# A change to a kernel

A Trainium2 kernel in raw Bass for eight cores. Each change is traced through the code before it is run; then its result is given, and at the end why.

## The inputs

From the reference program:

~~~python
kernel_name = 'mk_decoder_preln_d2_seqx_r4_8ad909'
~~~

The reference program's inputs, by name, type and shape, before any split over the cores:

~~~text
x: float32 [16, 128, 256]
ctx_1024: float32 [16, 128, 256]
mask_S2_ff1: float32 [128]
mask_BxS2_bk0: bool [16, 128]
L0_attn_Wq: float32 [256, 256]
L0_attn_Wk: float32 [256, 256]
L0_attn_Wv: float32 [256, 256]
L0_attn_Wo: float32 [256, 256]
L0_attn_bo: float32 [256]
L0_attn_rel_emb: float32 [17]
L0_xattn_Wq: float32 [256, 256]
L0_xattn_bq: float32 [256]
L0_xattn_Wk: float32 [256, 256]
L0_xattn_bk: float32 [256]
L0_xattn_Wv: float32 [256, 256]
L0_xattn_bv: float32 [256]
L0_xattn_Wo: float32 [256, 256]
L0_xattn_bo: float32 [256]
L0_ffn_gate_w: float32 [16, 256]
L0_ffn_w_gate_up: float32 [16, 256, 256]
L0_ffn_w_down: float32 [16, 128, 256]
L0_ffn_shared_w_gate: float32 [704, 256]
L0_ffn_shared_w_up: float32 [704, 256]
L0_ffn_shared_w_down: float32 [256, 704]
L0_ffn_shared_gate_w: float32 [1, 256]
L1_attn_Wq: float32 [256, 256]
L1_attn_Wk: float32 [256, 256]
L1_attn_Wv: float32 [512, 256]
L1_attn_Wg: float32 [512, 256]
L1_attn_Wgk1: float32 [32, 256]
L1_attn_Wgk2: float32 [256, 32]
L1_attn_bgk2: float32 [256]
L1_attn_Wout: float32 [256, 512]
L1_attn_rms_w: float32 [128]
L1_xattn_Wq: float32 [256, 256]
L1_xattn_bq: float32 [256]
L1_xattn_Wk: float32 [256, 256]
L1_xattn_bk: float32 [256]
L1_xattn_Wo: float32 [256, 256]
L1_xattn_bo: float32 [256]
L1_ffn_weight: float32 [256, 256]
L1_ffn_alpha: float32 [1]
L1_ffn_bias: float32 [256]
~~~

## The kernel

This version passes the check below. Parts that the changes do not touch are left out, as marked.

~~~python
from contextlib import ExitStack
import numpy as np
import concourse.bass as bass
from concourse import mybir
F32 = mybir.dt.float32
F32R = mybir.dt.float32r
I32 = mybir.dt.int32
U8 = mybir.dt.uint8
ALU = mybir.AluOpType
ACT = mybir.ActivationFunctionType
AX = mybir.AxisListType.X
NCORES = 8
# ... lines 13 to 18 left out
HD = D // H0
# ... lines 20 to 26 left out
VW = HD + 1
# ... lines 28 to 50 left out
N_CONST = _lay(CONST_AT, (("ident", P), ("quad", HC // 2), ("par", 2), ("means", 2 * P), ("trim", P), ("tri16", NE * NE), ("ones", P)))
# ... lines 52 to 64 left out
x_q_ps x_q km x_s_ps x_sum x_sum_low x_max x_max_low x_shift_low x_exp x_exp_low x_pT_ps x_pT x_o_ps x_inv x_part x_ctx0 x_ctx1 x_cT_ps x_cT x_out_ps
# ... lines 66 to 78 left out
def build(nc, A, out):
    with ExitStack() as ctx:
        def sb(name, shape, dt=F32):
            return ctx.enter_context(nc.sbuf_tensor("on_chip_" + name, shape, dt))
        S = {n: ctx.enter_context(nc.semaphore(n)) for n in SEMS}
        PS = ctx.enter_context(nc.psum_tensor("PS", [P, 8, 512], F32))
        X = sb("X", [P, T, D])
# ... lines 86 to 123 left out
        ident, quad, par, means, trim, ones = (const_of(n) for n in ("ident", "quad", "par", "means", "trim", "ones"))
# ... lines 125 to 138 left out
        va = sb("va", [P, T, H0, VW])
# ... lines 140 to 144 left out
        vx = sb("vx", [P, T, H0, VW])
        vlow = [sb(f"vlow{n}", [P, T, H0 // n, n * VW]) for n in (2, 4)]
        mx = sb("mx", [P, T, H0, 3])
# ... lines 148 to 211 left out
        L_A, L_X, L_E, L_G, L_M, L_F = range(LAYERS)
# ... lines 213 to 242 left out
        def ln_ps(layer, t):
            bank = own(t) if layer == L_X else (6 if layer == L_E else 4) + t
            return PS[:, bank, 0:D]
        def own(t):
            return 4 * t
        S_BANK = (1, 2, 7)
        PT_BANK = (5, 6)
        O_BANK = ((0, 3), (4, 3))
# ... lines 251 to 261 left out
        GQ = 4
        NQ = H0 // GQ
        def scores_of(n, level):
            at = {1: 0, 2: GQ * LV[1], 0: GQ * (LV[1] + LV[2])}[level]
            return sc2[n % 3][:, at:at + GQ * LV[level]].rearrange("p (h k) -> p h k", h=GQ)
        def pairs(t, q):
            n = t * NQ + q
            return 2 * n, 2 * n + 1
        @block.sync
        def _(sp):
# ... lines 272 to 290 left out
            sp.wait_ge(S["x_s_ps"], T * NQ)
# ... lines 292 to 308 left out
        def _(gp):
# ... lines 310 to 324 left out
            gp.affine_select(ident, zeros, [[-1, P]], ALU.not_equal, 1.0, base=0, channel_multiplier=1)\
# ... lines 326 to 330 left out
            gp.memset(va[:, :, :, HD:VW], 1.0).then_inc(S["filled"], 1)
            gp.memset(vx[:, :, :, HD:VW], 0.75).then_inc(S["filled"], 1)
# ... lines 333 to 346 left out
            def x_sum_low(t, q):
                n = t * NQ + q
                pair = scores_of(n, 1).rearrange("p h (k a) -> p h k a", a=2)
                gp.wait_ge(S["x_sum"], n + 1)
                gp.tensor_tensor(scores_of(n, 2), pair[:, :, :, 0], pair[:, :, :, 1], ALU.add)\
# ... lines 352 to 359 left out
            def x_shift_low(t, q):
                n = t * NQ + q
                for lv in (1, 2):
# ... lines 363 to 365 left out
                    gp.tensor_tensor(s, s, over(mx[:, t, GQ * q:GQ * (q + 1), lv], 2, LV[lv]), ALU.subtract)\
# ... lines 367 to 445 left out
        def _(act):
# ... lines 447 to 498 left out
            def x_exp(t, q):
                n = t * NQ + q
                act.wait_ge(S["x_max"], n + 1)
                for i in range(GQ):
                    k = act.activation(scores_of(n, 0)[:, i, :], PS[:, S_BANK[n % 3], i * P:(i + 1) * P], ACT.Exp,
                                       bias=mx[:, t, GQ * q + i, 0:1])
                k.then_inc(S["x_exp"], 1)
            def x_exp_low(t, q):
                n = t * NQ + q
# ... lines 508 to 661 left out
                act.wait_ge(S["g_z_ps"], t + 1)
                for c in range(DC):
                    k = act.activation(g_t1[t][:, c, :], PS[:, 2 + t, c * P:(c + 1) * P], ACT.Abs,
                                       bias=col("l_bgk", c), scale=1.0)
                k.then_inc(S["g_abs"], 1)
            def g_exp(t):
                act.wait_ge(S["g_abs"], t + 1)
                act.activation(g_t1[t], g_t1[t], ACT.Exp, scale=-1.0).then_inc(S["g_exp"], 1)
            def g_ln(t):
                act.wait_ge(S["g_exp"], t + 1)
                act.activation(g_t1[t], g_t1[t], ACT.Ln, bias=1.0).then_inc(S["g_ln"], 1)
            def g_values(t):
                act.wait_ge(S["g_v_ps"], t + 1)
                act.activation(g_v[t], PS[:, 4 + t, :], ACT.Copy).then_inc(S["g_v"], 1)
            def g_eq(t):
                act.wait_ge(S["g_dq"], t + 1)
                act.activation(g_zb[t], g_zb[t], ACT.Exp, scale=1.0 / GATE_NORM).then_inc(S["g_eq"], 1)
            def g_ek(t):
                act.wait_ge(S[f"g_dk{t}"], 1)
                act.activation(g_kx[t], g_kx[t], ACT.Exp, scale=1.0 / GATE_NORM).then_inc(S["g_ek"], 1)
            def g_silu(t):
                act.wait_ge(S["g_g_ps"], t + 1)
                act.activation(g_gate[t], PS[:, t, :], ACT.Silu).then_inc(S["g_gate"], 1)
            def g_squares(t):
                for n in range(2):
                    act.wait_ge(S["g_o_ps"], 2 * t + n + 1)
                    if n:
                        act.wait_ge(S["g_y"], 2 * t + 1)
                    act.activation(g_sq[t][:, 2 * n:2 * n + 2], turned(t, n).rearrange("p (h t) -> p h t", h=2),
                                   ACT.Square).then_inc(S["g_sq"], 1)
            def m_keys():
                act.wait_ge(S["m_kq_ps"], 1)
                act.activation(m_kq.rearrange("p c t k -> p (c t k)"), PS[:, 3, :], ACT.Copy, scale=-1.0)\
                    .then_inc(S["m_kq"], 1)
            def m_exp(t):
                act.wait_ge(S["m_low"], t + 1)
                act.activation(m_e[t], m_s[t], ACT.Exp, bias=m_low[:, t:t + 1], scale=-1.0,
                               accum_out=m_sum[:, t:t + 1]).then_inc(S["m_exp"], 1)
            def m_turned(t):
                act.wait_ge(S["m_pT_ps"], t + 1)
                act.activation(m_pT[t], PS[:, 4 + t, P:2 * P], ACT.Copy).then_inc(S["m_pT"], 1)
            exp_ln_table()
            copy_T(L_G,0)
            copy_T(L_G,1)
            m_keys()
            g_gk1(0)
            g_gk1(1)
            g_abs(0)
            g_exp(0)
            g_ln(0)
            g_qks(0)
            g_abs(1)
            g_exp(1)
            g_ek(0)
            g_ln(1)
            g_eq(0)
            g_eq(1)
            g_qks(1)
            g_ek(1)
            g_values(0)
            g_silu(0)
            g_values(1)
            g_squares(0)
            g_silu(1)
            g_squares(1)
            copy_T(L_M,0)
            exp_ln_table()
            copy_T(L_M,1)
            m_exp(0)
            m_exp(1)
            m_turned(0)
            m_turned(1)
            copy_T(L_F,0)
            copy_T(L_F,1)
        @block.tensor
        def _(pe):
            def product(ps, lhsT, rhs, chunks=DC):
                for c in range(chunks):
                    m = pe.matmul(ps, lhsT(c), rhs(c), start=(c == 0), stop=(c == chunks - 1))
                return m
# ... lines 742 to 747 stand in the diff
                    pe.wait_ge(S["x_pT"], 2 * T * NQ)
                for c in range(DC):
                    m = pe.transpose(ln_ps(layer, t)[:, c * P:(c + 1) * P], xn[:, t, c * P:(c + 1) * P], ident)
                m.then_inc(S["ln_T_ps"], 1)
            def a_q(t):
                pe.wait_ge(S["ln_T"], nth(L_A, t))
                pe.wait_ge(S["ld_aw"], DMA)
                for oc in range(DC):
                    m = product(PS[:, 6 + t, oc * P:(oc + 1) * P],
                                lambda c: a_wq[:, c, oc * P:(oc + 1) * P], lambda c: xnT[:, c, t, :])
                m.then_inc(S["a_q_ps"], 1)
            def a_k(t):
                pe.wait_ge(S["ln_T"], nth(L_A, t))
                pe.wait_ge(S["ld_aw"], DMA)
                for oc in range(DC):
                    m = product(PS[:, 4 + t, oc * P:(oc + 1) * P],
                                lambda c: a_wk[:, c, oc * P:(oc + 1) * P], lambda c: xnT[:, c, t, :])
                m.then_inc(S["a_k_ps"], 1)
            def a_values(t):
                pe.wait_ge(S["a_kh"], t + 1)
                pe.wait_ge(S["ld_aw2"], DMA)
                product(PS[:, 4 + t, D:2 * D], lambda c: xnT[:, c, t, :], lambda c: a_wv[:, c, :])\
                    .then_inc(S["a_v_ps"], 1)
            def a_scores(t):
                pe.wait_ge(S["masks"], 3)
                if t:
                    pe.wait_ge(S["a_v"], 2)
                    pe.wait_ge(S["a_qT"], 2)
                for r in range(PAIRS):
                    pe.matmul(a_bank(t, r), ident_r, hide4.rearrange("p h k -> p (h k)"), start=True, stop=False)
                pe.wait_ge(S["a_qT"], t + 1)
                pe.wait_ge(S["a_kh"], t + 1)
                for c in range(DC):
                    for r in range(PAIRS):
                        m = pe.matmul(a_bank(t, r)[:, c * 2 * P:(c + 1) * 2 * P], a_qT[of_pair(r), t, c, :],
                                      a_km[of_pair(r), t, c].rearrange("p h k -> p (h k)"), start=False,
                                      stop=(c == DC - 1))
                m.then_inc(S["a_s_ps"], 1)
            def a_turn(t, g):
                pe.wait_ge(S["a_exp"], t * 4 + g + 1)
                pe.wait_ge(S["a_top"], t * 4 + (3 if g < 2 else 4))
                for h in range(4 * g, 4 * g + 4):
                    m = pe.transpose(a_bank(t, g)[:, (h % 4) * P:(h % 4 + 1) * P], sc[:, t, h, :], ident)
                m.then_inc(S["a_pT_ps"], 1)
            def a_av(t, g):
                if g == 0:
                    pe.wait_ge(S["a_v"], t + 1)
                    pe.wait_ge(S["filled"], 3)
                pe.wait_ge(S["a_pT"], t * 4 + g + 1)
                for h in range(4 * g, 4 * g + 4):
                    m = pe.matmul(PS[:, own(t), h * VW:(h + 1) * VW], pT[:, g, (h % 4) * P:(h % 4 + 1) * P], va[:, t, h, :],
                                  start=True, stop=True)
                m.then_inc(S["a_o_ps"], 1)
            def a_ctx_T(t):
                pe.wait_ge(S["a_ctx"], t + 1)
                for c in range(DC):
                    m = pe.transpose(PS[:, own(t), c * P:(c + 1) * P], cx[:, t, c * P:(c + 1) * P], ident)
                m.then_inc(S["a_cT_ps"], 1)
            def a_out(t):
                pe.wait_ge(S["a_cT"], t + 1)
                product(PS[:, own(t), D:2 * D], lambda c: cxT[:, t, c, :], lambda c: a_wo[:, c, :])\
                    .then_inc(S["a_out_ps"], 1)
            def keys_of_context(w, bank, done):
                for oc in range(DC):
                    m = product(PS[:, bank, oc * D:(oc + 1) * D], lambda c: w[:, c, oc * P:(oc + 1) * P],
                                lambda c: ctxT[:, c, :, :].rearrange("p t k -> p (t k)"))
                m.then_inc(S[done], 1)
            def x_k():
                pe.wait_ge(S["ld_ctx"], DMA)
                pe.wait_ge(S["ld_xw"], DMA)
                pe.wait_ge(S["a_pT"], 2)
                keys_of_context(x_wk, 1, "x_k_ps")
            def x_v():
                pe.wait_ge(S["ld_ctx"], DMA)
                pe.wait_ge(S["ld_xw"], DMA)
                pe.wait_ge(S["a_pT"], 3)
                for t in range(T):
                    m = product(PS[:, 2, t * D:(t + 1) * D], lambda c: ctxT[:, c, t, :], lambda c: x_wv[:, c, :])
                m.then_inc(S["x_v_ps"], 1)
            def x_v_low():
                pe.wait_ge(S["x_k"], 1)
                pe.wait_ge(S["x_v"], 1)
                pe.wait_ge(S["a_pT"], 4)
                pe.wait_ge(S["ld_const2"], DMA)
                for n in range(2):
                    for t in range(T):
                        m = pe.matmul(PS[:, VL_BANK[n], t * D:(t + 1) * D].rearrange("p (h d) -> p h d", h=H0),
                                      means[:, n * P:(n + 1) * P], vx[:, t, :, 0:HD], start=True, stop=True)
                m.then_inc(S["x_vl_ps"], 1)
            def m_k():
                pe.wait_ge(S["ld_m"], DMA)
                pe.wait_ge(S["x_pT"], 2 * T * NQ - 1)
                keys_of_context(m_wk, 5, "m_k_ps")
            def m_values():
                pe.wait_ge(S["ld_m"], DMA)
                pe.wait_ge(S["x_exp"], T * NQ)
                for t in range(T):
                    m = product(PS[:, 2, t * D:(t + 1) * D], lambda c: ctxT[:, c, t, :], lambda c: m_wo[:, c, :])
                m.then_inc(S["m_v_ps"], 1)
            def x_q(t):
                pe.wait_ge(S["ln_T"], nth(L_X, t))
                for oc in range(DC):
                    m = product(PS[:, own(t), D + oc * P:D + (oc + 1) * P],
                                lambda c: x_wq[:, c, oc * P:(oc + 1) * P], lambda c: xnT[:, c, t, :])
                m.then_inc(S["x_q_ps"], 1)
            def x_scores(t, c):
                n = t * NQ + 2 * c
                pe.wait_ge(S["x_q"], t + 1)
                pe.wait_ge(S["km"], t * DC + c + 1)
# ... lines 857 to 863 stand in the diff
                for half in range(2):
                    lanes = slice(half * P // 2, (half + 1) * P // 2)
                    pe.matmul(PS[:, S_BANK[(n + half) % 3], :], xq[lanes, t, c, :],
                              km[lanes, t, c].rearrange("p h k -> p (h k)"), start=True, stop=True)\
                        .then_inc(S["x_s_ps"], 1)
            def x_turn(t, q, j):
                n = t * NQ + q
                m = pairs(t, q)[j]
                bank = PT_BANK[m % 2]
                pe.wait_ge(S["x_exp"], n + 1)
                pe.wait_ge(S["x_exp_low"], 2 * n + 2)
                if m < 2:
                    pe.wait_ge(S["a_pT"], 4 + bank % 4 + 1)
                else:
                    pe.wait_ge(S["x_pT"], m - 1)
                turns = [scores_of(n, 0)[:, 2 * j, :], scores_of(n, 0)[:, 2 * j + 1, :],
                         scores_of(n, 1)[:, 2 * j:2 * j + 2].rearrange("p h k -> p (h k)"),
                         scores_of(n, 2).rearrange("p h k -> p (h k)")]
                for i, probs in enumerate(turns[0:4 if j == 0 else 3]):
                    k = pe.transpose(PS[:, bank, i * P:(i + 1) * P], probs, ident)
                k.then_inc(S["x_pT_ps"], 1)
            def x_av(t, q, j):
                m = pairs(t, q)[j]
                bank = O_BANK[t][q // 2]
                if q == 0 and j == 0:
                    pe.wait_ge(S["x_v"], 1)
                    pe.wait_ge(S["x_vl"], 1)
                    pe.wait_ge(S["x_q"], t + 1)
                    pe.wait_ge(S["a_pT"], 2 * 4)
                if t and q == 2 and j == 0:
                    pe.wait_ge(S["x_part"], 2)
                pe.wait_ge(S["x_pT"], m + 1)
                h = GQ * q + 2 * j
                first = h % (H0 // 2)
                products = [(0, first, vx[:, t, h, :]), (0, first + 1, vx[:, t, h + 1, :]),
                            (1, first, vlow[0][:, t, h // 2, :]), (2, first, vlow[1][:, t, q, :])]
                for i, (level, head, values) in enumerate(products[0:4 if j == 0 else 3]):
                    o = (level * H0 // 2 + head) * VW
                    k = pe.matmul(PS[:, bank, o:o + VW * max(1, 2 * level)], pT2[:, m % 4, i * P:(i + 1) * P], values,
                                  start=True, stop=True)
                k.then_inc(S["x_o_ps"], 1)
            def x_ctx_T(t):
                pe.wait_ge(S[f"x_ctx{t}"], (4, 2)[t])
                for c in range(DC):
                    m = pe.transpose(PS[:, own(t), c * P:(c + 1) * P], cx[:, t, c * P:(c + 1) * P], ident)
                m.then_inc(S["x_cT_ps"], 1)
            def x_out(t):
                pe.wait_ge(S["x_cT"], t + 1)
                product(PS[:, own(t), D:2 * D], lambda c: cxT[:, t, c, :], lambda c: x_wo[:, c, :])\
                    .then_inc(S["x_out_ps"], 1)
            pe.wait_ge(S["filled"], 1)
            keep_warm(16, 0, xq[:, 0, 0, :])
            pe.wait_ge(S["masks"], 1)
            for t in range(T):
                ln_T(L_A, t)
            keep_warm(4, 0, xq[:, 0, 0, :])
            a_q(0)
            a_k(0)
            a_k(1)
            a_scores(0)
            a_values(0)
            a_values(1)
            a_q(1)
            a_turn(0,0)
            a_scores(1)
            a_av(0,0)
            a_turn(0,1)
            a_turn(0,2)
            a_turn(0,3)
            a_av(0,1)
            a_av(0,2)
            a_av(0,3)
            x_k()
            a_ctx_T(0)
            x_v()
            a_out(0)
            a_turn(1,0)
            a_turn(1,1)
            a_turn(1,2)
            x_v_low()
            ln_T(L_X,0)
            x_q(0)
            a_av(1,0)
# ... lines 947 to 962 stand in the diff
            x_scores(1,0)
            x_turn(0,2,0)
            x_av(0,1,0)
            x_turn(0,2,1)
            x_av(0,1,1)
            x_turn(0,3,0)
            x_av(0,2,0)
            x_turn(0,3,1)
            x_scores(1,1)
            x_turn(1,0,0)
            x_av(0,2,1)
            x_turn(1,0,1)
            x_av(0,3,0)
            x_av(0,3,1)
            x_turn(1,1,0)
            x_turn(1,1,1)
            x_av(1,0,0)
            x_av(1,0,1)
            x_turn(1,2,0)
            x_turn(1,2,1)
            x_av(1,1,0)
            x_ctx_T(0)
            x_av(1,1,1)
            x_av(1,2,0)
            x_out(0)
            x_turn(1,3,0)
            x_turn(1,3,1)
            x_av(1,2,1)
            x_av(1,3,0)
            x_av(1,3,1)
            m_k()
            x_ctx_T(1)
            ln_T(L_E,0)
            x_out(1)
            m_values()
            ln_T(L_E,1)
            keep_warm(6)
            def gate_up(b):
                n = rows_of(b)
                pe.wait_ge(S["w_low"], b + 1)
                if b == 0:
                    pe.wait_ge(S["e_xhigh"], T)
                if b >= NU:
                    pe.wait_ge(S["hh"], b - NU + 1)
                elif b == 2:
                    pe.wait_ge(S["m_v"], 1)
                halves = ((wgu_high, x_high), (wgu_low, x_high), (wgu_high, x_low))
                steps = [(w, x, c) for w, x in halves for c in range(DC)]
                for g in range(2) if n > FE // 2 else (slice(0, 2),):
                    for i, (w, x, c) in enumerate(steps):
                        if b == 0 and x is x_low and c == 0:
                            pe.wait_ge(S["e_xlow"], T)
                        ps = PS[0:n, b % NU, g * D:(g + 1) * D] if n > FE // 2 else PS[0:2 * n, b % NU, 0:T * P]
                        m = pe.matmul(ps, half_of(w[b % NW], b)[:, g, c, :], x[:, c, :, :].rearrange("p t k -> p (t k)"),
                                      start=(i == 0), stop=(i == len(steps) - 1))
                m.then_inc(S["gu_ps"], 1)
            def down_sum(b, t):
                e = b - NS
                return PS[:, 6 + t, 0:D] if plain(b) else PS[:, 4 + e % 2, t * D:(t + 1) * D]
            def plain_down(b):
                n = rows_of(b)
                pe.wait_ge(S["hh"], b + 1)
                if b >= NS:
                    pe.wait_ge(S["acc"], 1)
                for t in range(T):
                    m = pe.matmul(down_sum(b, t), hh[0:n, b % NH, t * P:(t + 1) * P], down_of(b),
                                  start=(b == 0 or b >= NS), stop=(b >= NS - 1))
                m.then_inc(S["d_ps"], 1)
            def down(b):
                e = b - NS
                pe.wait_ge(S["dn_low"], e + 1)
                pe.wait_ge(S["hh_low"], e + 1)
                if e >= 2:
                    pe.wait_ge(S["acc"], e)
                halves = ((hh_high, wdn_high), (hh_high, wdn_low), (hh_low, wdn_high))
                for t in range(T):
                    for i, (h, w) in enumerate(halves):
                        m = pe.matmul(down_sum(b, t), h[:, b % NW, t * P:(t + 1) * P], w[:, e % NDN],
                                      start=(i == 0), stop=(i == len(halves) - 1))
                m.then_inc(S["d_ps"], 1)
# ... lines 1043 to 1108 left out
                m.then_inc(S["g_a_ps"], 1)
            def g_attend(t):
                pe.wait_ge(S["g_at"], t + 1)
                pe.wait_ge(S["g_v"], t + 1)
                pe.wait_ge(S["g_min"], t + 1)
                for h in range(H1):
                    m = pe.matmul(turned(t, h // 2)[:, (h % 2) * P:(h % 2 + 1) * P], g_v[t][:, h * P:(h + 1) * P],
                                  g_at[t][:, h % 2, h // 2, :], start=True, stop=True)
                    if h % 2:
                        m.then_inc(S["g_o_ps"], 1)
            def g_sum(t):
                pe.wait_ge(S["g_sq"], 2 * t + 2)
                for h in range(H1):
                    m = pe.matmul(PS[:, 4 + t, 2 * D - H1 + h:2 * D - H1 + h + 1], g_sq[t][:, h, :], ones[:, 0:1], start=True,
                                  stop=True)
                m.then_inc(S["g_ss_ps"], 1)
            def g_out(t, n):
                pe.wait_ge(S["g_wo"], 1)
                pe.wait_ge(S["g_y"], 2 * t + 2 - n)
                if n == 0:
                    pe.wait_ge(S["g_sq"], 2 * t + 2)
                for h in (2 * n, 2 * n + 1):
                    m = pe.matmul(PS[:, (0 if n else 6) + t, (h % 2) * D:(h % 2 + 1) * D],
                                  g_gate[t][:, h * P:(h + 1) * P], l_wo[:, h, :], start=True, stop=True)
                m.then_inc(S["g_out_ps"], 1)
            def m_fold():
                pe.wait_ge(S["m_k"], 1)
                for oc in range(DC):
                    m = product(PS[:, 3, oc * D:(oc + 1) * D], lambda c: m_wq[:, c, oc * P:(oc + 1) * P],
                                lambda c: mkT[:, c].rearrange("p t k -> p (t k)"))
                m.then_inc(S["m_kq_ps"], 1)
            def m_bias():
                pe.wait_ge(S["m_hide"], 2)
                product(PS[:, 2, 0:D], lambda c: m_nbq[:, c, :], lambda c: mkT[:, c].rearrange("p t k -> p (t k)"))\
                    .then_inc(S["m_kb_ps"], 1)
            def m_scores(t):
                pe.wait_ge(S["m_kq"], 1)
                pe.wait_ge(S["ln_T"], nth(L_M, t))
                product(PS[:, 2 + t, 0:P], lambda c: xnT[:, c, t, :], lambda c: m_kq[:, c, t, :])\
                    .then_inc(S["m_s_ps"], 1)
            def m_turn(t):
                pe.wait_ge(S["m_exp"], t + 1)
                pe.transpose(PS[:, 4 + t, P:2 * P], m_e[t], ident).then_inc(S["m_pT_ps"], 1)
            def m_attend(t):
                pe.wait_ge(S["m_v"], 1)
                pe.wait_ge(S["m_pT"], t + 1)
                pe.matmul(PS[:, 6 + t, D:2 * D], m_pT[t], m_v[:, t, :], start=True, stop=True).then_inc(S["m_o_ps"], 1)
            def f_out(t):
                pe.wait_ge(S["w_step"], 5)
                pe.wait_ge(S["ln_T"], nth(L_F, t))
                product(PS[:, 2 + t, 0:D], lambda c: xnT[:, c, t, :], lambda c: f_w[:, c, :]).then_inc(S["f_out_ps"], 1)
            def gap_warm(n):
                pe.wait_ge(S["acc"], NE - 1)
                keep_warm(n, 5)
            m_bias()
            m_fold()
            gap_warm(5)
            ln_T(L_G,0)
            gap_warm(4)
            ln_T(L_G,1)
            g_gk1(0)
            g_qks(0)
            g_z(0)
            g_gk1(1)
            g_qks(1)
            g_z(1)
            g_values(0)
            g_values(1)
            g_gates(0)
            g_gates(1)
            g_scores(0)
            g_scores(1)
            g_attend(0)
            keep_warm(0)
            g_attend(1)
            g_sum(0)
            g_out(0,1)
            g_out(0,0)
            g_sum(1)
            g_out(1,1)
# ... lines 1189 to 1194 stand in the diff
            m_turn(0)
            m_turn(1)
            m_attend(0)
            m_attend(1)
            keep_warm(1)
            keep_warm(2)
            keep_warm(1)
            keep_warm(0)
            ln_T(L_F,0)
            ln_T(L_F,1)
            f_out(0)
            f_out(1)
            keep_warm(2)
        @block.vector
        def _(dv):
            def ln_stats(layer, t):
                i = nth(layer, t) - 1
                if layer:
                    dv.wait_ge(S["x_done"], nth(layer - 1, t))
                dv.bn_stats(ln_st[:, i, :], X[:, t]).then_inc(S["ln_stats"], 1)
                dv.wait_ge(S["ln_stats"], i + 1)
                dv.bn_aggr(ln_mv[:, i, :], ln_st[:, i, :]).then_inc(S["ln_aggr"], 1)
                dv.wait_ge(S["ln_aggr"], i + 1)
                dv.tensor_scalar(ln_var[:, i:i + 1], ln_mv[:, i, 1:2], EPS, None, ALU.add).then_inc(S["ln_var"], 1)
            def ln_apply(layer, t):
                i = nth(layer, t) - 1
                dv.wait_ge(S["ln_rstd"], i + 1)
                dv.tensor_scalar(xn[:, t], X[:, t], ln_mv[:, i, 0:1], ln_rs[:, i:i + 1], ALU.subtract, ALU.mult)\
                    .then_inc(S["ln_xn"], 1)
            def norm(layer):
                for t in range(T):
                    ln_stats(layer, t)
                for t in range(T):
                    ln_apply(layer, t)
            def a_split(t):
                dv.wait_ge(S["ld_const"], 2 * DMA)
                dv.wait_ge(S["a_k_ps"], t + 1)
                dv.tensor_tensor(a_km[:, t], over(two(PS[:, 4 + t, 0:D]), 2, 2), over(over(par, 1, DC), 3, P), ALU.mult)\
                    .then_inc(S["a_kh"], 1)
            def a_lowest(t, g):
                dv.wait_ge(S["a_s_ps"], t + 1)
                dv.wait_ge(S["rel"], 1)
                for h in range(4 * g, 4 * g + 4):
                    k = dv.tensor_tensor_reduce(sc[:, t, h, :], a_score(t, h), nA[:, :], 1.0, -BIG, ALU.mult, ALU.max,
                                                top[:, t, h:h + 1])
                k.then_inc(S["a_top"], 1)
                if not by_pool(t, g):
                    dv.wait_ge(S["a_top"], t * 4 + g + 1)
                    dv.tensor_scalar(low[:, t, 4 * g:4 * g + 4], top[:, t, 4 * g:4 * g + 4], -float(HD) ** -0.5, None,
                                     ALU.mult).then_inc(S["a_low"], 1)
            def a_norm(t):
                dv.wait_ge(S["a_o_ps"], (t + 1) * 4)
                o = PS[:, own(t), 0:H0 * VW].rearrange("p (h d) -> p h d", h=H0)
                dv.reciprocal(o_inv[:, t].unsqueeze(2), o[:, :, HD:VW]).then_inc(S["a_inv"], 1)
                dv.wait_ge(S["a_inv"], t + 1)
                dv.tensor_tensor(cx[:, t].rearrange("p (h d) -> p h d", h=H0), o[:, :, 0:HD],
                                 over(o_inv[:, t], 2, HD), ALU.mult).then_inc(S["a_ctx"], 1)
            def a_add(t):
                dv.wait_ge(S["a_out_ps"], t + 1)
                dv.wait_ge(S["biased"], t + 1)
                dv.tensor_tensor(X[:, t], PS[:, own(t), D:2 * D], X[:, t], ALU.add).then_inc(S["x_done"], 1)
            def x_values():
                dv.wait_ge(S["filled"], 4)
                dv.wait_ge(S["vlow_filled"], 8)
                dv.wait_ge(S["ld_rows"], DMA)
                dv.wait_ge(S["x_v_ps"], 1)
                for t in range(T):
                    k = dv.tensor_tensor(vx[:, t, :, 0:HD], heads(PS[:, 2, t * D:(t + 1) * D]), heads(row("x_bv")),
                                         ALU.add)
                k.then_inc(S["x_v"], 1)
            def heads(ap):
                return ap.rearrange("p (h d) -> p h d", h=H0)
            def x_values_low():
                dv.wait_ge(S["vlow_filled"], 8)
                dv.wait_ge(S["x_vl_ps"], 1)
                for n, v in enumerate(vlow):
                    heads_at_once = 2 * (n + 1)
                    w = P // heads_at_once
                    means_of = PS[:, VL_BANK[n], :].rearrange("p (t g i d) -> p t g i d", t=T, g=H0 // heads_at_once,
                                                         i=heads_at_once)
                    for i in range(heads_at_once):
                        k = dv.tensor_copy(v[i * w:(i + 1) * w, :, :, i * VW:i * VW + HD],
                                           means_of[i * w:(i + 1) * w, :, :, i])
                k.then_inc(S["x_vl"], 1)
            def x_gate():
                dv.wait_ge(S["x_sig"], 2)
                dv.tensor_scalar(col("x_sm"), col("x_sm"), 1.0, None, ALU.add).then_inc(S["x_sigmoid"], 1)
                dv.wait_ge(S["x_sigmoid"], 1)
                dv.reciprocal(col("x_sm"), col("x_sm")).then_inc(S["x_sigmoid"], 1)
# ... lines 1284 to 1301 stand in the diff
                dv.wait_ge(S["x_sum"], n + 1)
                dv.tensor_reduce(best[:, :, 1], scores_of(n, 1), AX, ALU.max).then_inc(S["x_max_low"], 1)
                dv.wait_ge(S["x_sum_low"], n + 1)
                dv.tensor_reduce(best[:, :, 2], scores_of(n, 2), AX, ALU.max).then_inc(S["x_max_low"], 1)
            def x_norm(t, half):
                dv.wait_ge(S["x_o_ps"], 2 * (t * NQ + 2 * half + 2))
                n = 2 * t + half + 1
                o = PS[:, O_BANK[t][half], 0:8 * 3 * VW].rearrange("p (l h d) -> p h l d", h=8, l=3)
                dv.reciprocal(o2_inv[:, half].unsqueeze(3), o[:, :, :, HD:VW]).then_inc(S["x_inv"], 1)
                dv.wait_ge(S["x_inv"], n)
                if t:
                    dv.wait_ge(S["x_ctx0"], 2 * half + 2)
                dv.tensor_tensor(o2_part[:, half], o[:, :, :, 0:HD], over(o2_inv[:, half], 3, HD), ALU.mult)\
                    .then_inc(S["x_part"], 1)
                if t == 0:
                    return
                dv.wait_ge(S["x_part"], n)
                dv.tensor_reduce(cx[:, t, half * P:(half + 1) * P].rearrange("p (h d) -> p h d", h=8),
                                 o2_part[:, half].rearrange("p h l d -> p h d l"), AX, ALU.add)\
                    .then_inc(S["x_ctx1"], 1)
            def x_add(t):
                dv.wait_ge(S["x_out_ps"], t + 1)
                dv.wait_ge(S["biased"], T + t + 1)
                dv.scalar_tensor_tensor(out=X[:, t], in0=PS[:, own(t), D:2 * D], scalar=col("x_sm"), in1=X[:, t],
                                        op0=ALU.mult, op1=ALU.add).then_inc(S["x_done"], 1)
            for v in vlow:
                dv.memset(v[:, :, :, :], 0.0).then_inc(S["vlow_filled"], 1)
            dv.wait_ge(S["vlow_filled"], 2)
            for n, v in zip((2, 4), vlow):
                for i in range(n):
                    rows_at = slice(i * P // n, (i + 1) * P // n)
                    dv.memset(v[rows_at, :, :, i * VW + HD:(i + 1) * VW], 3.0).then_inc(S["vlow_filled"], 1)
            dv.wait_ge(S["ld_x"], DMA)
            norm(L_A)
            def e_x_low(t):
                dv.wait_ge(S["e_xhigh"], t + 1)
                dv.tensor_tensor(x_low[:, :, t, :], two(ln_ps(L_E, t)), x_high.bitcast(F32)[:, :, t, :], ALU.subtract)\
                    .then_inc(S["e_xlow"], 1)
            a_split(0)
            a_split(1)
            a_lowest(0,0)
            a_lowest(0,1)
            a_lowest(0,2)
            a_lowest(0,3)
            a_lowest(1,0)
            a_lowest(1,1)
            a_lowest(1,2)
            a_lowest(1,3)
            a_norm(0)
            x_values()
            a_add(0)
            ln_stats(L_X,0)
# ... lines 1354 to 1387 stand in the diff
            x_add(0)
            ln_stats(L_E,0)
            x_norm(1,1)
            ln_apply(L_E,0)
            x_add(1)
            ln_stats(L_E,1)
            e_x_low(0)
            ln_apply(L_E,1)
            e_x_low(1)
            def route():
                dv.wait_ge(S["logits"], 1)
                dv.tensor_reduce(l1[:, :], lg[:, :, 0:NE], AX, ALU.max).then_inc(S["top1"], 1)
                dv.wait_ge(S["top1"], 1)
                dv.tensor_tensor(lg_exp[:, :, :], lg[:, :, 0:NE], over(l1[:, :], 2, NE), ALU.subtract)\
                    .then_inc(S["shift_l"], 1)
                yield
                for t in range(T):
                    li, lj = over(lg[:, t, 0:NE], 2, NE), over(lg[:, t, 0:NE], 1, NE)
                    dv.tensor_tensor(cmp[:, t], lj, li, ALU.is_gt)
                    dv.tensor_tensor(cmq[:, t], lj, li, ALU.is_equal).then_inc(S["ranked"], 1)
                    yield
                dv.wait_ge(S["ranked"], T)
                for t in range(T):
                    k = dv.tensor_tensor(cmq[:, t], cmq[:, t], tri16, ALU.mult)
                k.then_inc(S["ranked"], 1)
                yield
                dv.wait_ge(S["ranked"], T + 1)
                dv.tensor_tensor(cmp.rearrange("p a b c -> p (a b c)"), cmp.rearrange("p a b c -> p (a b c)"),
                                 cmq.rearrange("p a b c -> p (a b c)"), ALU.add).then_inc(S["ranked"], 1)
                yield
                dv.wait_ge(S["ranked"], T + 2)
                dv.tensor_reduce(rank[:, :, :], cmp, AX, ALU.add).then_inc(S["ranked"], 1)
                yield
                dv.wait_ge(S["ranked"], T + 3)
                dv.wait_ge(S["exp_l"], 1)
                dv.scalar_tensor_tensor(out=comb[:, :, 0:NE], in0=rank[:, :, :], scalar=2.0, in1=lg_exp[:, :, :],
                                        op0=ALU.is_lt, op1=ALU.mult).then_inc(S["selected"], 1)
                dv.wait_ge(S["expg"], 1)
                dv.tensor_scalar(comb[:, :, NE:NE + 1], comb[:, :, NE:NE + 1], 1.0, None, ALU.add)\
                    .then_inc(S["selected"], 1)
                dv.wait_ge(S["selected"], 1)
                dv.tensor_reduce(wsum[:, :], comb[:, :, 0:NE], AX, ALU.add).then_inc(S["selected"], 1)
                dv.wait_ge(S["selected"], 2)
                dv.reciprocal(comb[:, :, NE:NE + 1], comb[:, :, NE:NE + 1]).then_inc(S["comb"], 1)
                yield
                dv.wait_ge(S["selected"], 3)
                dv.reciprocal(wsum[:, :], wsum[:, :]).then_inc(S["selected"], 1)
                dv.wait_ge(S["selected"], 4)
                dv.tensor_tensor(comb[:, :, 0:NE], comb[:, :, 0:NE], over(wsum[:, :], 2, NE), ALU.mult)\
                    .then_inc(S["comb"], 1)
                yield
            def ternary_step():
                dv.wait_ge(S["ld_m"], DMA)
                dv.tensor_reduce(f_stat[:, 0:1], f_w.rearrange("p c n -> p (c n)"), AX, ALU.add,
                                 apply_absolute_value=True).then_inc(S["w_tot"], 1)
            def ternary_limits():
                dv.wait_ge(S["w_mean"], 1)
                dv.tensor_scalar(f_stat[:, 1:2], PS[:, 5, 0:1], 1.0 / (D * D), 0.7, ALU.mult, ALU.mult)\
                    .then_inc(S["w_step"], 1)
                dv.wait_ge(S["w_step"], 1)
                dv.tensor_scalar(f_stat[:, 2:3], f_stat[:, 1:2], -1.0, None, ALU.mult).then_inc(S["w_step"], 1)
            def ternary():
                fw, flt = f_w.rearrange("p c n -> p (c n)"), x_wq.rearrange("p c n -> p (c n)")
                dv.wait_ge(S["w_step"], 2)
                dv.tensor_scalar(flt, fw, f_stat[:, 2:3], None, ALU.is_lt).then_inc(S["w_step"], 1)
                dv.wait_ge(S["w_step"], 3)
                dv.scalar_tensor_tensor(out=fw, in0=fw, scalar=f_stat[:, 1:2], in1=flt, op0=ALU.is_gt,
                                        op1=ALU.subtract).then_inc(S["w_step"], 1)
                dv.wait_ge(S["w_step"], 4)
                dv.tensor_scalar(fw, fw, col("f_alpha"), None, ALU.mult).then_inc(S["w_step"], 1)
            def prepare():
                dv.wait_ge(S["ld_gla"], 6 * DMA)
                dv.tensor_scalar(l_wo[:, :, :], l_wo[:, :, :], col("l_rms"), None, ALU.mult).then_inc(S["g_wo"], 1)
                yield
                dv.tensor_scalar(m_hide.rearrange("p t k -> p (t k)"), pad4[:, :].bitcast(U8), BIG, None, ALU.mult)\
                    .then_inc(S["m_hide"], 1)
                for c in range(DC):
                    k = dv.tensor_scalar(m_nbq[:, c, :], ones, col("m_bq", c), -1.0, ALU.mult, ALU.mult)
                k.then_inc(S["m_hide"], 1)
                yield
# ... lines 1468 to 1665 left out
def constants():
    p, k = np.arange(P)[:, None], np.arange(P)[None, :]
    e = np.arange(NE)
    pieces = {
        "ident": p == k,
# ... lines 1671 to 1723 left out
    for core in range(NCORES):
# ... lines 1725 to 1739 left out
~~~

## The check

Each version is built for the chip and then run in the instruction-level simulator with its race detector on. The run must end, and the outputs must be finite and agree with the reference within bounds. A version can fail by a data race, a semaphore race, a deadlock, NaN or inf, wrong values, a read of memory that it has not written, or a refusal by the build. The simulator fills memory that was never written with NaN and refuses most reads of bytes that still belong to an earlier tile.

## Change 1, to the kernel above

~~~diff
--- before.py
+++ after.py
@@ -742,6 +742,8 @@
             def keep_warm(n, bank=0, operand=ident):
                 for _ in range(n):
                     pe.matmul(PS[:, bank, 0:P], operand, operand, start=True, stop=True)
+            def fill(bank):
+                pe.matmul(PS[:, bank, 8 * 3 * VW:8 * 3 * VW + 96], ident, ident[:, 0:96], start=True, stop=True)
             def ln_T(layer, t):
                 pe.wait_ge(S["ln_xn"], nth(layer, t))
                 if layer == L_E:
@@ -857,7 +859,6 @@
                 if n == 0:
                     pe.wait_ge(S["x_vl"], 1)
                 else:
-                    pe.wait_ge(S["x_sum"], n - 1)
                     pe.wait_ge(S["x_exp"], n - 1)
                 if n == 2:
                     pe.wait_ge(S["a_pT"], 4 + 4)
@@ -947,16 +948,24 @@
             a_turn(1,3)
             x_scores(0,0)
             a_av(1,1)
+            fill(4)
             a_av(1,2)
+            fill(4)
             a_av(1,3)
+            fill(4)
             a_ctx_T(1)
             a_out(1)
+            fill(4)
             x_turn(0,0,0)
+            fill(4)
             x_scores(0,1)
+            fill(4)
             x_turn(0,0,1)
             ln_T(L_X,1)
             x_turn(0,1,0)
+            fill(4)
             x_av(0,0,0)
+            fill(4)
             x_q(1)
             x_turn(0,1,1)
             x_av(0,0,1)
@@ -1189,6 +1198,7 @@
             g_out(1,0)
             keep_warm(14,2)
             ln_T(L_M,0)
+            keep_warm(3,2)
             ln_T(L_M,1)
             m_scores(0)
             m_scores(1)
@@ -1284,18 +1294,15 @@
                 dv.wait_ge(S["x_sigmoid"], 2)
                 dv.tensor_scalar(row("x_bo"), row("x_bo"), 2.0, col("x_sm"), ALU.mult, ALU.mult)\
                     .then_inc(S["x_bias"], 1)
-            def x_pair(t, q):
+            def x_max(t, q):
                 n = t * NQ + q
                 dv.wait_ge(S["x_s_ps"], n + 1)
                 if n >= 3:
                     dv.wait_ge(S["x_pT_ps"], 2 * (n - 2))
-                pair = PS[:, S_BANK[n % 3], :].rearrange("p (h k a) -> p h k a", h=GQ, a=2)
+                s = PS[:, S_BANK[n % 3], :].rearrange("p (h k) -> p h k", h=GQ)
+                pair = s.rearrange("p h (k a) -> p h k a", a=2)
                 dv.tensor_reduce(scores_of(n, 1), pair, AX, ALU.add).then_inc(S["x_sum"], 1)
-            def x_max(t, q):
-                n = t * NQ + q
-                dv.wait_ge(S["x_s_ps"], n + 1)
-                dv.tensor_reduce(mx[:, t, GQ * q:GQ * (q + 1), 0], PS[:, S_BANK[n % 3], :].rearrange("p (h k) -> p h k", h=GQ),
-                                 AX, ALU.max, negate=True).then_inc(S["x_max"], 1)
+                dv.tensor_reduce(mx[:, t, GQ * q:GQ * (q + 1), 0], s, AX, ALU.max, negate=True).then_inc(S["x_max"], 1)
             def x_max_low(t, q):
                 n = t * NQ + q
                 best = mx[:, t, GQ * q:GQ * (q + 1)]
@@ -1354,34 +1361,26 @@
             x_gate()
             ln_apply(L_X,0)
             x_values_low()
-            x_pair(0,0)
             x_max(0,0)
             x_max_low(0,0)
             a_norm(1)
-            x_pair(0,1)
             x_max(0,1)
             x_max_low(0,1)
             a_add(1)
             ln_stats(L_X,1)
             ln_apply(L_X,1)
-            x_pair(0,2)
             x_max(0,2)
             x_max_low(0,2)
-            x_pair(0,3)
             x_max(0,3)
             x_max_low(0,3)
-            x_pair(1,0)
             x_max(1,0)
             x_max_low(1,0)
-            x_pair(1,1)
             x_max(1,1)
             x_max_low(1,1)
-            x_pair(1,2)
             x_max(1,2)
             x_max_low(1,2)
             x_norm(0,0)
             x_norm(0,1)
-            x_pair(1,3)
             x_max(1,3)
             x_max_low(1,3)
             x_norm(1,0)
~~~

### Trace

1. The diff, hunk by hunk.
- `fill(bank)` is new: a PE matmul of `ident` against `ident[:, 0:96]` into `PS[:, bank, 8 * 3 * VW:8 * 3 * VW + 96]`, `start=True`, with no wait and no increment.
- `x_scores`: `pe.wait_ge(S["x_sum"], n - 1)` is dropped, and the `x_exp` wait stays.
- PE order: eight `fill(4)` calls between `a_av(1,1)` and `x_q(1)`.
- PE order: `keep_warm(3,2)` between `ln_T(L_M,0)` and `ln_T(L_M,1)`, bank 2, columns 0:P.
- DVE: `x_pair` is folded into `x_max`: sum, then negated max, one pair of waits.
- DVE order: the eight `x_pair` calls vanish, each having stood directly before its `x_max`.

2. Sizes. `means_of` splits a 512-column bank as `(t g i d)` with T = 2, so D = 256. `a_turn(t, g)` covers heads `4 * g` to `4 * g + 3` for g = 0..3, so H0 = 16. `HD = D // H0` = 16 and `VW = HD + 1` = 17. Then 8*3*17 = 408, and `fill(4)` writes columns 408:504 of bank 4. That is 96 columns inside a bank of 512. `ident` is [P, P] in SBUF and fp32 output goes to PSUM, so the operand forms match those of `keep_warm`. Legality closes.

3. Who else uses bank 4? `own(t)` is `4 * t`, so `own(1)` = 4. Among its users in this stretch and after:
- `a_av(1,g)` writes `h * VW:(h + 1) * VW`, up to column 272.
- `a_norm(1)` on DVE reads `PS[:, own(t), 0:H0 * VW]`, columns 0:272.
- `a_ctx_T(1)` writes 0:256.
- `a_out(1)` writes `PS[:, own(t), D:2 * D]`, columns 256:512.
- `a_add(1)` on DVE reads `PS[:, own(t), D:2 * D]`, columns 256:512.
- `ln_T(L_X,1)` writes 0:256, since `ln_ps` gives `own(t)` for L_X.
- `x_q(1)` writes 256:512.
- `x_av(1,..)` uses `O_BANK[1]` = (4, 3); for half 0 its columns are 0:408, which explains the choice of 408.
The spare columns 408:504 are spare against `x_av`. They lie inside the 256:512 of `a_out(1)`.

4. The first two fills, after `a_av(1,1)` and `a_av(1,2)`. Does `start=True` harm the neighbours? The Trainium skill (PSUM) says such a matmul clears the written bits of the bank over its quadrants, not the data. The `a_av` products are each `start=True, stop=True`, so no open group loses a sum. `a_norm(1)` waits for `a_o_ps` 8, which `a_av(1,3)` supplies later in the PE order. Matmuls complete in program order, so these two fills land before the DVE read. These two close.

5. The third fill, after `a_av(1,3)`. The increment `m.then_inc(S["a_o_ps"], 1)` makes the count 8 and releases `a_norm(1)`, which reads bank 4 on all partitions. The fill is queued directly behind, with nothing to hold it; the next wait on PE, `a_ctx` 2, comes afterwards in `a_ctx_T(1)`. The columns 408:504 and 0:272 are disjoint, but the bank and the quadrants are the same. The Trainium skill (PSUM) states that a TensorE write and a VectorE read of one bank and quadrant at one time is an error even at disjoint columns. Nothing in the code orders the two, so a bank conflict is open here.

6. The fourth fill, after `a_out(1)`. The sequence on PE is:
- `product(PS[:, own(t), D:2 * D], ...).then_inc(S["a_out_ps"], 1)`, count 2;
- `fill(4)`, an identity product into columns 408:504;
- `x_turn(0,0,0)`, waiting for `x_exp` 1 and `x_exp_low` 2;
- `fill(4)` again.
On DVE, `a_add(t)` waits `dv.wait_ge(S["a_out_ps"], t + 1)` = 2 and `biased` 2, then reads columns 256:512. Is the fill held until `a_add(1)` has read? A wait on `x_done` or on a later DVE increment could do so, and no wait at all stands between `a_out(1)` and the fill. Is `a_add(1)` held until the fill is over? From PE it waits only for the increment on the product that precedes the fill. So the write of 408:504 and the read of 256:512 overlap in bytes and nothing orders them.

7. What values result? If the fill lands first, columns 152:248 of the attention output for t = 1 become identity columns, and `X[:, 1]` takes them up. If DVE reads first or meanwhile, there is a collision in the bank. No order gives a correct program guaranteed by a semaphore. Could DVE already have read before the fill is issued? No wait forces that, and PE runs the fill directly behind the product while DVE must still see the semaphore.

8. The fifth and sixth fills. Does an earlier wait put them after `a_add(1)`? `x_turn(0,0,0)` waits on the exponents of n = 0. Those come from `x_max(0,0)` and `x_max_low(0,0)`, which DVE issues before `a_norm(1)` and `a_add(1)`. So the fifth is not ordered after the read. `x_scores(0,1)`, with n = 2, waits for `x_exp` 1 and `a_pT` 8, again nothing of `x_done`; the sixth fill is unordered too. `ln_T(L_X,1)` waits for `ln_xn`, which follows `a_add(1)` on DVE, so only the last two fills lie behind the read.

9. The last two fills, after `x_turn(0,1,0)` and `x_av(0,0,0)`. They precede `x_q(1)`, whose first product of each chunk has `start=True` and overwrites columns 256:512. The values close. The copy of `ln_T(L_X,1)` out of bank 4 may be running; its engine and waits are left out, so the conflict there is not claimed.

10. The dropped `x_sum` wait. `x_scores` with n = 2, 4, 6 overwrites the score banks of tiles up to n - 2. It waits `x_exp` n - 1, so the exponents of tiles 0..n-2 are done. `x_exp(k)` waits `x_max` k + 1. In the merged `x_max` the sum stands before the maximum on the same DVE queue, strict FIFO, and the Trainium skill (VectorE) says an unheld next operation may start earlier but describes a DRAIN between operations. Both are reads of the same bank in order; the later one's completion stands for the earlier. Whether the detector follows that is not printed; this is a smaller doubt than step 6.

11. The merged `x_max`. The waits `x_s_ps` n + 1 and `x_pT_ps` 2(n - 2) for n >= 3 are kept ahead of both reduces. The counts of `x_sum` and `x_max` stay one per tile. For n = 1, `x_s_ps` 2 is met by the two halves of `x_scores(0,0)`; for n = 7, `x_s_ps` 8 is met by `x_scores(1,1)`. No cycle is added.

12. `keep_warm(3,2)`. It writes bank 2, columns 0:128, before `m_scores(0)` writes the same columns with `start=True`. `keep_warm(14,2)` already stands before `ln_T(L_M,0)`, and `ln_T(L_M,0)` waits only on norms and copies. `m_bias` put its result in `PS[:, 2, 0:D]` far earlier. Its reader is left out, but `g_z` fills the same bank after it. No finding.

13. Weighing. The unordered pair of step 6, PE writing `PS[:, 4, 408:504]` against DVE reading `PS[:, 4, 256:512]`, stands on every schedule, with the bank conflict of step 5 just before it. Wrong values would follow if no detector stopped the run, but a detector meets the race first. The forecast is a data race in bank 4.

Verdict before the run: it fails with a data race (chance of passing: 3 in 100).

### Result

The version failed with a data race.

~~~text
PsumBankConflict: PSUM bank conflict (core 0): DVE READ(PS) and the earlier PE WRITE(PS) both use PSUM bank 4, partitions 0-31, and nothing orders them: the earlier instruction is PE instruction #159 and engine DVE is only synchronized with PE instructions through #158.
Prior Instruction I-1077 :  PE Matmult out=[dt.float32@PS_set+2456:[[4096, 128], [1, 96]]] in=[dt.float32@on_chip_const_set:[[902, 128], [1, 96]], dt.float32@on_chip_const_set:[[902, 128], [1, 128]]] start_tensor_calc=True stop_tensor_calc=True tile_size=(128, 128) tile_position=(0, 0) 
Current Instruction I-2148 : DVE Reciprocal wait:S[a_o_ps]>=8 out=[dt.float32@on_chip_o_inv_set+16:[[32, 128], [1, 16]]] in=[dt.float32@PS_set+2064:[[4096, 128], [17, 16]]]  update:S[a_inv]++1
~~~

## Trying a fix

Step 5 found it: PE #159, writing at 2456 = 4 * 512 + 408, is the `fill(4)` after `a_av(1,3)`. The Reciprocal of `a_norm(1)`, reading from 2064 in bank 4, waits `a_o_ps` 8, which covers PE only through #158. The fills need a bank without a reader.

~~~diff
--- before.py
+++ after.py
@@ -949,22 +949,22 @@
             x_scores(0,0)
             a_av(1,1)
-            fill(4)
+            fill(3)
             a_av(1,2)
-            fill(4)
+            fill(3)
             a_av(1,3)
-            fill(4)
+            fill(3)
             a_ctx_T(1)
             a_out(1)
-            fill(4)
+            fill(3)
             x_turn(0,0,0)
-            fill(4)
+            fill(3)
             x_scores(0,1)
-            fill(4)
+            fill(3)
             x_turn(0,0,1)
             ln_T(L_X,1)
             x_turn(0,1,0)
-            fill(4)
+            fill(3)
             x_av(0,0,0)
-            fill(4)
+            fill(3)
             x_q(1)
             x_turn(0,1,1)
~~~

All eight fills move to bank 3, likely free once `x_v_low` has waited `a_pT` 4 and `x_scores(0,0)` has waited `x_vl` 1. Its next printed use is `x_av(0,2,0)`, later on PE, and `x_norm(0,1)` waits for products behind every fill. This also clears `a_add(1)` and the copy after `ln_T(L_X,1)`. The risk is an unprinted reader of bank 3, or the dropped `x_sum` wait, though the maximum follows the sum on DVE. No count changes. Chance of passing: 90 in 100.

The patched version passed the check.

The run confirms that the eight `fill(3)` calls pass with the rest of the change kept; no chip ran the patched version. The patch cures the fault, gives up no fill and adds no wait. "The fills need a bank without a reader" says too much: `x_norm(0,1)` reads bank 3, but later and ordered, and the first two fills were already ordered in bank 4. The choice of bank 3 rested partly on left-out lines, those that define `VL_BANK` and `a_bank`; that no unordered access to the bank remains is shown by the run, in the simulator.

## Why change 1 failed

The deciding rule is in the Trainium skill on PSUM: two engines must not be in one bank and quadrant at once, even at disjoint columns. The simulator enforces it for pairs that nothing orders. Before the change no `fill` existed, so PE wrote nothing to bank 4 between the last product of `a_av(1,3)` and the wait for `a_ctx` in `a_ctx_T(1)`. A chip would be exposed too: by the skill page an overlap gives an error status and mostly wrong data to the reader.

The trace in hindsight. Step 5 decided it. Step 13 is wrong in ranking "The unordered pair of step 6" first: the message names step 5's pair, met earlier, so no bytes overlap in the reported conflict (408:504 against 0:272). Step 12 is false in "waits only on norms and copies": for `L_M`, `ln_T` waits for `ln_xn` alone; the other branch is for `L_E`. Step 7 is false in "If DVE reads first or meanwhile, there is a collision in the bank": a read that ends before the fill starts collides with nothing and sees the right values; the fault is that no semaphore guarantees that order. For the same reason "Wrong values would follow" in step 13 holds only on some schedules.

The second fault, found in step 6, a fill into 408:504 while `a_add(1)` may read 256:512, follows from the code, was not reported, and is gone from the patched version. The doubts of steps 10 and 12 close for the simulator: the patched version keeps the dropped `x_sum` wait, the merged `x_max` and `keep_warm(3,2)`.

To carry over. To carry over: when filler matmuls without semaphores are added, check each against every read or write of its whole PSUM bank by another engine, free columns included: a fill queued behind the increment that releases a reader is not ordered with that read by that increment; a wait between the increment and the fill that covers the end of the read orders the two, and so does a wait of the reader for the increment of a product, or of an explicit drain, behind the fill.
